# A change to a kernel

A Trainium2 kernel in raw Bass. Each change is traced through the code before it is run; then its result is given, and at the end why.

## The inputs

From the reference program:

~~~python
kernel_name = 'mk_dlrm_tower_d1_rec_r8_09a21f'
~~~

The reference program's inputs, by name, type and shape:

~~~text
dense_ctx: float32 [1024, 16]
ids: int32 [1024, 32]
tbl_0: float32 [1000, 64]
tbl_1: float32 [1000, 64]
tbl_2: float32 [12500, 64]
tbl_3: float32 [1250, 64]
tbl_4: float32 [125000, 64]
tbl_5: float32 [125000, 64]
tbl_6: float32 [1000, 64]
tbl_7: float32 [1250, 64]
tbl_8: float32 [125000, 64]
tbl_9: float32 [1000, 64]
tbl_10: float32 [12500, 64]
tbl_11: float32 [12500, 64]
tbl_12: float32 [1000, 64]
tbl_13: float32 [1250, 64]
tbl_14: float32 [1250, 64]
tbl_15: float32 [1250, 64]
tbl_16: float32 [12500, 64]
tbl_17: float32 [12500, 64]
tbl_18: float32 [1250, 64]
tbl_19: float32 [1000, 64]
tbl_20: float32 [1250, 64]
tbl_21: float32 [12500, 64]
tbl_22: float32 [12500, 64]
tbl_23: float32 [1000, 64]
tbl_24: float32 [1250, 64]
tbl_25: float32 [1250, 64]
tbl_26: float32 [12500, 64]
tbl_27: float32 [1000, 64]
tbl_28: float32 [1000, 64]
tbl_29: float32 [1000, 64]
tbl_30: float32 [1000, 64]
tbl_31: float32 [1000, 64]
W_top1: float32 [512, 512]
b_top1: float32 [512]
W_top2: float32 [512, 256]
b_top2: float32 [256]
W_top3: float32 [256, 1]
L0_rec_W: float32 [496, 64, 64]
~~~

## The kernel

This version passes the check below.

~~~python
from contextlib import ExitStack
import numpy as np
import concourse.bass as bass
from concourse import mybir
ALU = mybir.AluOpType
ACT = mybir.ActivationFunctionType
AX = mybir.AxisListType
F32 = mybir.dt.float32
P = 128
B = 1024
F = 32
D = 64
FP = F // 2
BANK = 512
QB = 256
QT = QB // P
TILES = B // P
UNITS = [(0, 1), (1, 2), (3, 2), (5, 2), (7, 1)]
LAST = len(UNITS) - 1
NPAIR = F * (F - 1) // 2
NCTX = 16
CHUNKS = 4
SUMS = 64
H1, H2 = 512, 256
MLP_SUMS = H1 // P + H2 // P + 1
RING = 3
LAG = 2
TURN = 8
COLUMN_PRODS = 6
ROW_PRODS = 5
FIRST_BATCHES = [2, 1, 1, 1, 1, 1, 1, 2, 2, 2, 2]
LAST_BATCHES = [4, 2, 2, 2, 2, 2, 1, 1]
MLP_STAGES = [("zT", 0), ("layer1", 0), ("layer1", 1), ("layer1", 2), ("layer1", 3), ("layer2", 0), ("layer2", 1), ("layer3", 0)]
MLP_APART = 6
X_WAIT, MLP_WAIT = 8, 24
NARROW, WORK, OWN, SUM, SET, TRANSPOSE, LAYER, SWITCH, RELOAD = 0.69, 0.85, 1.85, 0.2, 0.15, 0.12, 1.72, 0.1, 0.12
MULTIPLY, ROWSUM_DVE, ROWSUM_ACT, ROWSUM_POOL, COPY, RELU, SIGNAL = 1.26, 1.3, 3.9, 4.8, 0.6, 0.47, 0.12
GATHER_FIRST, GATHER, LANDING, W_FIRST, W_PAIR = 3.5, 1.25, 6.0, 6.0, 0.1
ACT_SLACK, DVE_SLACK, MARGIN, NEAR, POOL_AFTER = 0.5, 1.0, 0.6, 0.3, 4
def first_pair(i):
    return sum(F - 1 - a for a in range(i))
def pair(i, j):
    return first_pair(i) + j - i - 1
def w_base(m):
    return sum(F - 2 * a for a in range(m))
W_COLUMNS = w_base(FP)
def row_chunks(m):
    return [] if m > 10 else {3: [12, 8], 2: [12, 7], 1: [12, 8], 0: [12, 7]}.get(m, [12])
def column_groups(m):
    return [k for k in range(m + 1, FP) if not any(c <= k < c + 4 for c in row_chunks(m))]
ROW_UNITS = [(m, c) for m in range(FP - 1, -1, -1) for c in row_chunks(m)]
def tiles(u):
    return UNITS[u][1]
def make_slots():
    slots, single = [], None
    for m in range(FP - 1, -1, -1):
        ks = column_groups(m)
        if m % 8 == 0:
            slots.append(m)
        if len(ks) % 2:
            if single is None:
                single = (m, ks[-1])
            else:
                slots.append((single, (m, ks[-1])))
                single = None
            ks = ks[:-1]
        slots += [((m, k), (m, k + 1)) for k in reversed(ks[::2])]
    return slots
SLOTS = make_slots()
def least_field(x):
    return min(m for m, k in x[2]) if x[0] == "columns" else x[3] if x[0] == "rows" else x[2]
def make_work():
    columns, rows = [], []
    for u in range(len(UNITS)):
        columns += [("own", u, slot) if isinstance(slot, int) else ("columns", u, slot) for slot in SLOTS]
        rows += [("rows", u, t, m, c) for m, c in ROW_UNITS for t in range(tiles(u))]
    return columns, rows
def by_rows(x):
    return x[0] == "rows"
COLUMN_PIECES, ROW_PIECES = [[sum(x[1] < u for x in pieces) for u in range(len(UNITS) + 1)] for pieces in make_work()]
GATHERS = 2 * FP * TILES
AHEAD, APART, LAG = 44, 1.02, 4
FIRST_AHEAD, FIRST_APART = 16, 0.5
W1_BEFORE = [96, 100, 104, 108]
def first_gather(u, m):
    return 2 * FP * UNITS[u][0] + 2 * tiles(u) * (FP - 1 - m)
WITHIN = [sum(x[1] == 0 and least_field(x) >= FP - n for pieces in make_work() for x in pieces) for n in range(FP + 1)]
def pieces_before(g):
    n = int(max((g - AHEAD) * APART, (g - FIRST_AHEAD) * FIRST_APART if g < 2 * FP else 0))
    if g // 2 - LAG <= FP:
        n = min(n, WITHIN[max(0, g // 2 - LAG)])
    return max(0, n)
def z_row(v):
    return 32 * (v % 4) + 2 * (v % SUMS // 4)
def w1_rows():
    index = np.zeros((P, CHUNKS), np.int32)
    for a, slot in enumerate(SLOTS):
        if isinstance(slot, int):
            for g in range(4):
                for r in (0, 1):
                    m = slot + 2 * g + 1 - r
                    index[z_row(2 * a + g // 2) + r, g % 2] = pair(2 * m, 2 * m + 1)
            continue
        for half, (m, k) in enumerate(slot):
            for odd in (0, 1):
                for j in (0, 1):
                    index[z_row(2 * a + odd) + j, half] = pair(2 * m + odd, 2 * k + j)
    of = np.zeros(2 * P, np.int32)
    for n, (m, c) in enumerate(ROW_UNITS):
        for odd in (0, 1):
            for j in range(8):
                of[16 * n + 8 * odd + j] = pair(2 * m + odd, 2 * c + j)
    of[2 * P - NCTX:] = NPAIR + np.arange(NCTX)
    index[:, 2:] = of.reshape(2, P).T
    return index
def make_batches():
    batches = []
    for u in range(len(UNITS)):
        m = FP
        for n in {0: FIRST_BATCHES, LAST: LAST_BATCHES}.get(u, [2] * (FP // 2)):
            batches.append((u, list(range(m - 1, m - 1 - n, -1))))
            m -= n
    return batches
class Order:
    def __init__(self):
        self.columns, self.rows = make_work()
        self.batches = make_batches()
        self.plan, self.work = [], []
        self.pe = self.dve = self.act = self.pool = self.bank = 0.0
        self.fill, self.held, self.x_work = None, False, 0
        self.end, self.gathered = [], []
        self.left = [0.0] * RING
        self.column_work, self.row_work, self.waiting = [], [], []
        self.row_end, self.sum_end, self.z_end = {}, {}, {}
        self.sums = self.batch = 0
        self.x_ready = {}
        self.mlp, self.stage, self.mlp_ready, self.mlp_work = 0, 0, 0.0, -99
        self.w_ready, t = {}, W_FIRST
        for m in range(FP - 1, -1, -1):
            t += (2 * (F - 1 - 2 * m) - 1) * W_PAIR
            self.w_ready[m] = t
    def done(self, u):
        return len(self.column_work) >= COLUMN_PIECES[u + 1] and len(self.row_work) >= ROW_PIECES[u + 1]
    def landed(self, u, m):
        last = first_gather(u, m) + 2 * tiles(u) - 1
        return self.gathered[last] + LANDING if self.gathers_until(last + 1) else None
    def gathers_until(self, end):
        while len(self.gathered) < end:
            g = len(self.gathered)
            begin = self.gathered[-1] if g else GATHER_FIRST
            if g in W1_BEFORE:
                begin += GATHER
            for u in range(2, len(UNITS)):
                if g == first_gather(u, FP - 1):
                    if not self.done(u - 2):
                        return False
                    begin = max(begin, max(e for e, x in zip(self.end, self.work) if x[1] <= u - 2) + SIGNAL)
            n = pieces_before(g)
            if n > len(self.end):
                return False
            if n:
                begin = max(begin, self.end[n - 1] + SIGNAL)
            self.gathered.append(begin + GATHER)
        return True
    def on_pe(self, what, begin, length):
        late = begin > self.pe + 0.01
        self.pe = max(begin, self.pe) + (SWITCH if what != self.fill else RELOAD if late else 0) + length
        self.fill = what
    def on_act(self, length):
        self.act = max(self.act, self.pe + SIGNAL) + length
        return self.act
    def by_act(self, n):
        self.act = max(self.act, self.end[self.row_work[n]] + SIGNAL) + ROWSUM_ACT
        self.row_end[n] = self.act
        self.plan += [("rowsum0", self.row_work[n]), ("rowsum1", self.row_work[n])]
    def by_dve(self, n):
        self.dve = max(self.dve, self.end[self.row_work[n]] + SIGNAL) + ROWSUM_DVE
        self.row_end[n] = self.dve
        self.plan.append(("rowsum", self.row_work[n]))
    def by_pool(self, n):
        self.pool = max(self.pool, self.end[self.row_work[n]] + SIGNAL) + ROWSUM_POOL
        self.row_end[n] = self.pool
        self.plan.append(("poolsum", self.row_work[n]))
    def sum_rows(self, now, limit):
        gathered = self.landed(LAST, 0)
        while self.waiting:
            ready = self.end[self.row_work[self.waiting[0]]] + SIGNAL
            if max(self.act, ready) <= now + ACT_SLACK:
                self.by_act(self.waiting.pop(0))
            elif gathered is not None and max(self.pool, gathered - POOL_AFTER, ready) <= now + ACT_SLACK:
                self.by_pool(self.waiting.pop(0))
            elif max(self.dve, ready) + ROWSUM_DVE <= limit + DVE_SLACK:
                self.by_dve(self.waiting.pop(0))
            else:
                return
    def force_rows(self):
        n = self.waiting.pop(0)
        ready = self.end[self.row_work[n]] + SIGNAL
        (self.by_dve if max(self.dve, ready) + ROWSUM_DVE <= max(self.act, ready) + ROWSUM_ACT else self.by_act)(n)
    def x_candidate(self):
        if self.batch < len(self.batches) and not self.held:
            q, fields = self.batches[self.batch]
            rows = self.landed(q, fields[-1])
            if rows is not None:
                return max(rows, self.bank) + SIGNAL
        return None
    def sum_candidate(self):
        a = self.sums // 2
        if a + TURN // 2 > len(self.column_work) or self.end[self.column_work[a + TURN // 2 - 1]] + SIGNAL > self.pe + NEAR:
            return None
        i = self.sums // SUMS
        if i and self.sums % SUMS == SUMS - TURN and (self.mlp, self.stage) < (i - 1, 5):
            return None
        return max(self.pe, self.z_end[i - 1] + SIGNAL) if self.sums % SUMS == 0 and i else self.pe
    def mlp_candidate(self):
        u = self.mlp
        if u > LAST or u == LAST and self.stage:
            return None
        what, n = MLP_STAGES[self.stage]
        if what == "zT":
            pieces = ROW_PIECES[u + 1]
            if len(self.row_work) < pieces or any(r < pieces for r in self.waiting):
                return None
            ready = max(self.row_end[r] for r in range(pieces))
        elif (what, n) == ("layer1", 0):
            if u not in self.z_end or not self.gathers_until(W1_BEFORE[-1] + 1):
                return None
            ready = max(self.z_end[u], self.mlp_ready, self.gathered[W1_BEFORE[-1]] + LANDING)
        else:
            ready = self.mlp_ready
        if n % 2 == 0 and what != "zT":
            if len(self.work) - self.mlp_work < MLP_APART and len(self.work) < len(self.columns) + len(self.rows):
                return None
            ready = max(ready, self.bank)
        return max(ready + SIGNAL + NEAR, self.pe)
    def column_candidate(self):
        n = len(self.column_work)
        if n == len(self.columns) or n >= COLUMN_PRODS and 2 * (n - COLUMN_PRODS) + 1 not in self.sum_end:
            return None
        kind, q, of = self.columns[n]
        ms = [m for m, k in of] if kind == "columns" else range(of, of + 8)
        if (q, min(ms)) not in self.x_ready:
            return None
        ready = max(self.x_ready[q, min(ms)], self.left[len(self.work) % RING]) + SIGNAL
        return max([self.pe, ready] + [self.w_ready[m] for m in ms])
    def row_candidate(self):
        n = len(self.row_work)
        if n == len(self.rows):
            return None
        q, m = self.rows[n][1], least_field(self.rows[n])
        a = len(self.column_work)
        if (q, m) not in self.x_ready or a < len(self.columns) and q > self.columns[a][1] + 1 \
                or q - 2 > self.mlp or q - 2 == self.mlp and self.stage == 0:
            return None
        ready = max(self.x_ready[q, m], self.left[len(self.work) % RING]) + SIGNAL
        if n >= ROW_PRODS:
            if n - ROW_PRODS not in self.row_end:
                return None
            ready = max(ready, self.row_end[n - ROW_PRODS] - WORK)
        return max(self.pe, ready, self.w_ready[m])
    def take_x(self, begin):
        q, fields = self.batches[self.batch]
        self.on_pe("x", begin, SET + tiles(q) * len(fields) * TRANSPOSE)
        self.plan.append(("x", self.batch))
        self.bank = self.on_act(COPY)
        for m in fields:
            self.x_ready[q, m] = self.bank
        self.batch += 1
    def take_sum(self, begin):
        self.on_pe("sum", begin, TURN * SUM * tiles(self.sums // SUMS) / QT)
        for v in range(self.sums, self.sums + TURN):
            self.plan.append(("sum", v))
            self.sum_end[v] = self.pe
        self.sums += TURN
        if self.sums % SUMS == 0:
            self.z_end[self.sums // SUMS - 1] = self.on_act(COPY)
    def take_mlp(self, begin):
        what, n = MLP_STAGES[self.stage]
        layer = LAYER * tiles(self.mlp) / QT
        self.on_pe("x", begin, {"zT": SET + 4 * TRANSPOSE, "layer3": layer / 2}.get(what, layer))
        self.plan.append((what, self.mlp if what == "zT" else (self.mlp, n)))
        self.held = what not in ("zT", "layer3") and n % 2 == 0
        if not self.held:
            self.bank = self.mlp_ready = self.on_act(COPY if what in ("zT", "layer3") else 2 * RELU)
            self.mlp_work = len(self.work)
        else:
            self.mlp_ready = self.pe
        self.stage += 1
        if self.stage == len(MLP_STAGES):
            self.mlp, self.stage = self.mlp + 1, 0
    def take_work(self, x, begin):
        share = 1 if by_rows(x) else tiles(x[1]) / QT
        length = (OWN if x[0] == "own" else WORK) * share
        self.on_pe(x[0] == "own", begin, length)
        self.sum_rows(max(begin, self.pe - length), self.pe + SIGNAL)
        w, n = len(self.work), len(self.row_work)
        begin = max(self.dve, self.pe + SIGNAL)
        if by_rows(x) and n >= ROW_PRODS:
            begin = max(begin, self.row_end[n - ROW_PRODS])
        self.dve = begin + (2 if x[0] == "own" else 1) * (MULTIPLY if share == 1 else NARROW)
        self.work.append(x)
        self.end.append(self.dve)
        self.left[w % RING] = self.dve
        self.plan.append(("work", w))
        if by_rows(x):
            self.waiting.append(n)
            self.row_work.append(w)
        else:
            self.column_work.append(w)
    def place(self, x, taken, until):
        u = x[1]
        return u + (taken - until[u]) / (until[u + 1] - until[u])
    def next(self):
        found = {"x": self.x_candidate(), "sum": self.sum_candidate(), "mlp": self.mlp_candidate(),
                 "row": self.row_candidate(), "column": self.column_candidate()}
        found = {what: begin for what, begin in found.items() if begin is not None}
        if not found:
            if self.waiting:
                self.force_rows()
                return True
            return False
        delay = {what: begin + (MARGIN if what == "x" else 0) for what, begin in found.items()}
        soon = max(self.pe + NEAR / 2, min(delay.values()) + NEAR / 6)
        found = {what: begin for what, begin in found.items() if delay[what] <= soon}
        work = "row" in found or "column" in found
        if work and self.fill not in ("sum", "x"):
            if len(self.work) - self.x_work < X_WAIT and self.batch > len(FIRST_BATCHES):
                found.pop("x", None)
            if len(self.work) - self.mlp_work < MLP_WAIT:
                found.pop("mlp", None)
        if "x" in found:
            self.take_x(found["x"])
            self.x_work = len(self.work)
        elif "sum" in found:
            self.take_sum(found["sum"])
        elif "mlp" in found:
            self.take_mlp(found["mlp"])
        else:
            a, n = len(self.column_work), len(self.row_work)
            if "row" in found and ("column" not in found or self.place(self.rows[n], n, ROW_PIECES)
                                   <= self.place(self.columns[a], a, COLUMN_PIECES)):
                self.take_work(self.rows[n], found["row"])
            else:
                self.take_work(self.columns[a], found["column"])
        return True
def make_plan():
    order = Order()
    while order.next():
        pass
    plan = order.plan
    assert len(order.work) == COLUMN_PIECES[-1] + ROW_PIECES[-1]
    if ("zT", LAST) not in plan:
        plan.append(("zT", LAST))
    plan += [("layer1", (LAST, n)) for n in range(4)] + [("layer2", (LAST, n)) for n in range(2)] + [("layer3", (LAST, 0))]
    for n in (0, 1):
        first = next(w for w, x in enumerate(order.work) if x[0] == "own" and x[2] == 8 - 8 * n)
        plan.insert(plan.index(("work", first - 3)), ("wT", n))
    return plan, order.work, order.batches
def dlrm_tower(nc, dense_ctx, ids, tables, W, W1, b1, W2, b2, W3, w1_index, out):
    plan, work, batches = make_plan()
    ctx = ExitStack()
    with ctx:
        def sb(name, shape, dt=F32):
            return ctx.enter_context(nc.sbuf_tensor(name, shape, dt))
        def sem(name):
            return ctx.enter_context(nc.semaphore(name))
        ids_sb = sb("ids_sb", [P, TILES, F], mybir.dt.int32)
        w1_index_sb = sb("w1_index_sb", [P, CHUNKS], mybir.dt.int32)
        rows = sb("rows", [P, 2 * QT, F * D])
        w_sb = sb("w_sb", [P, W_COLUMNS, D])
        X = sb("X", [P, 2 * FP, QB])
        column_products = sb("column_products", [P, COLUMN_PRODS, 2, BANK])
        row_products = sb("row_products", [P, ROW_PRODS, 2, BANK])
        ident = sb("ident", [P, P])
        ones_window = sb("ones_window", [P, 62])
        z_nat = sb("z_nat", [P, 2 * QT, 2 * P])
        z = sb("z", [P, CHUNKS, QB])
        h1 = sb("h1", [P, H1 // P, QB])
        h2 = sb("h2", [P, H2 // P, QB])
        y = sb("y", [1, QB])
        w1_sb = sb("w1_sb", [P, CHUNKS, H1])
        w2_sb = sb("w2_sb", [P, H1 // P, H2])
        w3_sb = sb("w3_sb", [P, H2 // P])
        b1_sb = sb("b1_sb", [P, H1 // P])
        b2_sb = sb("b2_sb", [P, H2 // P])
        left = ctx.enter_context(nc.psum_tensor("left", [P, RING, 2, BANK], F32))
        turned = ctx.enter_context(nc.psum_tensor("turned", [P, BANK], F32))
        z_sum = ctx.enter_context(nc.psum_tensor("z_sum", [P, BANK], F32))
        ids_loaded = sem("ids_loaded")
        index_loaded = sem("index_loaded")
        context_loaded = [sem(f"context_loaded{b}") for b in (0, 1)]
        w1_loaded = sem("w1_loaded")
        mlp_loaded = sem("mlp_loaded")
        w_loaded = [sem(f"w_loaded{m}") for m in range(FP)]
        rows_gathered = [[sem(f"rows_gathered{b}_{m}") for m in range(FP)] for b in (0, 1)]
        ident_zeroed = sem("ident_zeroed")
        ident_ready = sem("ident_ready")
        window_ready = sem("window_ready")
        transposed = sem("transposed")
        copied = sem("copied")
        projected = sem("projected")
        multiplied = sem("multiplied")
        dve_summed = sem("dve_summed")
        act_summed = sem("act_summed")
        pool_summed = sem("pool_summed")
        halved = sem("halved")
        summed = sem("summed")
        z_copied = sem("z_copied")
        layer_summed = sem("layer_summed")
        layer_copied = sem("layer_copied")
        y_stored = sem("y_stored")
        slot, freed = {}, []
        turn, turn_freed = {}, []
        copies = {}
        for what, n in plan:
            if what == "work":
                slot[what, n] = len(freed)
                freed.append((multiplied, n + 1))
            elif what in ("x", "zT", "wT"):
                turn[what, n] = len(turn_freed)
                copies[what, n] = len(copies) + 1
                turn_freed.append((copied, len(copies)))
            elif what in ("layer1", "layer2") and n[0] == LAST and n[1] % 2 == 0:
                slot[what, n[1]] = len(freed)
                freed.append((layer_copied, MLP_SUMS * LAST + {"layer1": n[1] + 2, "layer2": 6}[what]))
            elif what in ("layer1", "layer2") and n[1] % 2 == 0 or what == "layer3":
                turn[what, n] = len(turn_freed)
                turn_freed.append((layer_copied, MLP_SUMS * n[0] + {"layer1": n[1] + 2, "layer2": 6, "layer3": 7}[what]))
        def claim(eng, n):
            if n >= RING:
                eng.wait_ge(*freed[n - RING])
            return n % RING
        def claim_turned(eng, n):
            if n:
                eng.wait_ge(*turn_freed[n - 1])
        x_ready = {(q, m): copies["x", n] for n, (q, fields) in enumerate(batches) for m in fields}
        columns_before, rows_before = [], []
        for x in work:
            n = len(columns_before)
            columns_before.append(sum(not by_rows(a) for a in work[:n]))
            rows_before.append(sum(by_rows(a) for a in work[:n]))
        row_work = [w for w, x in enumerate(work) if by_rows(x)]
        dve_sums = [n for what, n in plan if what == "rowsum"]
        act_sums = [n for what, n in plan if what == "rowsum1"]
        pool_sums = [n for what, n in plan if what == "poolsum"]
        work_of_unit = [max(w + 1 for w, x in enumerate(work) if x[1] <= u) for u in range(len(UNITS))]
        def wait_row_sums(eng, n):
            last = row_work[n - 1]
            for by, pieces in ((dve_summed, dve_sums), (act_summed, act_sums), (pool_summed, pool_sums)):
                done = sum(w <= last for w in pieces)
                if done:
                    eng.wait_ge(by, done)
        def z_nat_free(eng, q):
            if q >= 2:
                eng.wait_ge(transposed, copies["zT", q - 2])
        rows_until = [16 * 2 * sum(tiles(v) for v in range(u % 2, u + 1, 2)) for u in range(len(UNITS))]
        def columns_of(u):
            return P * tiles(u)
        block = ctx.enter_context(nc.Block())
        @block.sync
        def _(sp):
            sp.dma_start(ids_sb[:, :, :], ids.rearrange("(t p) f -> p t f", p=P)).then_inc(ids_loaded, 16)
            for m in range(FP - 1, -1, -1):
                for i in (2 * m, 2 * m + 1):
                    if i < F - 1:
                        a, pairs, odd = first_pair(i), F - 1 - i, i % 2
                        column = w_base(m) + 1 + odd
                        sp.dma_start(w_sb[D * odd:D * odd + D, column:column + pairs, :],
                                     W[a:a + pairs].rearrange("p d e -> d p e")).then_inc(w_loaded[m], 16)
                if m == FP // 2:
                    sp.dma_start(w1_index_sb[:, :], w1_index).then_inc(index_loaded, 16)
            def load_context(u):
                first, n = UNITS[u]
                slot = 2 * (u % 2)
                sp.dma_start(z_nat[:, slot:slot + n, 2 * P - NCTX:],
                             dense_ctx[P * first:P * (first + n), :].rearrange("(t p) f -> p t f", p=P)).then_inc(context_loaded[u % 2], 16)
            load_context(0)
            load_context(1)
            sp.dma_start(w2_sb[:, :, :], W2.rearrange("(c p) n -> p c n", p=P)).then_inc(mlp_loaded, 16)
            with nc.allow_non_contiguous_dma(reason="a few hundred words"):
                sp.dma_start(w3_sb[:, :], W3.rearrange("(c p) n -> p (c n)", p=P)).then_inc(mlp_loaded, 16)
                sp.dma_start(b1_sb[:, :], b1.rearrange("(c p) -> p c", p=P)).then_inc(mlp_loaded, 16)
                sp.dma_start(b2_sb[:, :], b2.rearrange("(c p) -> p c", p=P)).then_inc(mlp_loaded, 16)
            for u, (first, n) in enumerate(UNITS):
                sp.wait_ge(layer_copied, MLP_SUMS * (u + 1))
                sp.dma_start(out[P * first:P * (first + n), :].rearrange("b o -> o b"), y[:, 0:P * n]).then_inc(y_stored, 16)
                if u + 2 <= LAST:
                    load_context(u + 2)
            sp.wait_ge(y_stored, 16 * len(UNITS))
        @block.gpsimd
        def _(pool):
            nc.gpsimd.memset(ident[:, :], 0.0).then_inc(ident_zeroed, 1)
            pool.wait_ge(ident_zeroed, 1)
            nc.gpsimd.affine_select(out=ident[:, :], in_=ident[:, :], compare_op=ALU.not_equal, fill=1.0, base=0,
                                    pattern=[[-1, P]], channel_multiplier=1).then_inc(ident_ready, 1)
            pool.wait_ge(ids_loaded, 16)
            for u, (first, tiles_of_u) in enumerate(UNITS):
                if u >= 2:
                    pool.wait_ge(multiplied, work_of_unit[u - 2])
                for m in range(FP - 1, -1, -1):
                    for n in range(2 * tiles_of_u):
                        t, f, g = n // 2, 2 * m + n % 2, first_gather(u, m) + n
                        if g in W1_BEFORE:
                            c = W1_BEFORE.index(g)
                            if c == 0:
                                pool.wait_ge(index_loaded, 16)
                            pool.indirect_dma_start(
                                out=w1_sb[:, c, :], out_offset=None, in_=W1,
                                in_offset=bass.IndirectOffsetOnAxis(ap=w1_index_sb[:, c:c + 1], axis=0),
                            ).then_inc(w1_loaded, 16)
                        before = pieces_before(g)
                        if before:
                            pool.wait_ge(multiplied, before)
                        pool.indirect_dma_start(
                            out=rows[:, u % 2 * QT + t, f * D:(f + 1) * D], out_offset=None, in_=tables[f],
                            in_offset=bass.IndirectOffsetOnAxis(ap=ids_sb[:, first + t, f:f + 1], axis=0),
                        ).then_inc(rows_gathered[u % 2][m], 16)
            halvings = 0
            for what, w in plan:
                if what == "poolsum":
                    x, n = work[w], rows_before[w]
                    pool.wait_ge(multiplied, w + 1)
                    z_nat_free(pool, x[1])
                    column = 16 * ROW_UNITS.index(x[3:5])
                    of = row_products[:, n % ROW_PRODS, :, :].rearrange("p o (j d) -> p (o j) d", d=D)
                    d = D // 2
                    while d:
                        to = of[:, :, 0:d] if d > 1 else z_nat[:, x[1] % 2 * QT + x[2], column:column + 16].unsqueeze(2)
                        ins = nc.gpsimd.tensor_tensor(to, of[:, :, 0:d], of[:, :, d:2 * d], ALU.add)
                        if d > 1:
                            halvings += 1
                            ins.then_inc(halved, 1)
                            pool.wait_ge(halved, halvings)
                        d //= 2
                    ins.then_inc(pool_summed, 1)
        @block.vector
        def _(dve):
            nc.vector.memset(ones_window[:, :], 0.0).then_inc(window_ready, 1)
            dve.wait_ge(window_ready, 1)
            nc.vector.memset(ones_window[0:D, 30:31], 1.0).then_inc(window_ready, 1)
            nc.vector.memset(ones_window[D:P, 31:32], 1.0).then_inc(window_ready, 1)
            def multiply(w):
                dve.wait_ge(projected, w + 1)
                x, s = work[w], slot["work", w] % RING
                q = x[1]
                if not by_rows(x):
                    a, c = columns_before[w], columns_of(q)
                    to, of = [bank[:, :, 0:2 * c].rearrange("p o (g b) -> p o g b", b=c)
                              for bank in (column_products[:, a % COLUMN_PRODS, :, :], left[:, s, :, :])]
                    if a >= COLUMN_PRODS:
                        dve.wait_ge(summed, 2 * (a - COLUMN_PRODS + 1))
                    if x[0] == "own":
                        for r in (0, 1):
                            part, n = slice(D * r, D * r + D), q % 2 * FP + x[2] + 1 - r
                            ins = nc.vector.tensor_tensor(to[part], of[part],
                                                          X[part, n:n + 7:2, 0:c].rearrange("p (o g) b -> p o g b", o=2), ALU.mult)
                        ins.then_inc(multiplied, 1)
                        return
                    (m, k), (m2, k2) = x[2]
                    n = q % 2 * FP + k
                    fields = X[:, n:n + 1 + (k2 != k), 0:c].unsqueeze(1).to_broadcast([P, 2, 2, c])
                    nc.vector.tensor_tensor(to, of, fields, ALU.mult).then_inc(multiplied, 1)
                    return
                n = rows_before[w]
                if n >= ROW_PRODS:
                    wait_row_sums(dve, n - ROW_PRODS + 1)
                t, c = q % 2 * QT + x[2], x[4]
                nc.vector.tensor_tensor(row_products[:, n % ROW_PRODS, :, :], left[:, s, :, :],
                                        rows[:, t:t + 1, 2 * D * c:2 * D * (c + 4)].to_broadcast([P, 2, BANK]),
                                        ALU.mult).then_inc(multiplied, 1)
            def row_sum(w):
                x, n = work[w], rows_before[w]
                dve.wait_ge(multiplied, w + 1)
                z_nat_free(dve, x[1])
                column = 16 * ROW_UNITS.index(x[3:5])
                nc.vector.tensor_reduce(z_nat[:, x[1] % 2 * QT + x[2], column:column + 16],
                                        row_products[:, n % ROW_PRODS, :, :].rearrange("p o (j d) -> p (o j) d", d=D),
                                        AX.X, ALU.add).then_inc(dve_summed, 1)
            for what, n in plan:
                if what == "work":
                    multiply(n)
                elif what == "rowsum":
                    row_sum(n)
        @block.scalar
        def _(act):
            def copy_x(n):
                q, fields = batches[n]
                act.wait_ge(transposed, copies["x", n])
                if q >= 2:
                    act.wait_ge(multiplied, work_of_unit[q - 2])
                a, b = q % 2 * FP + fields[-1], q % 2 * FP + fields[0] + 1
                c = columns_of(q)
                ins = nc.scalar.activation(X[:, a:b, 0:c], turned[:, 0:c * (b - a)].rearrange("p (k b) -> p k b", b=c), ACT.Copy)
                ins.then_inc(copied, 1)
            def copy_wT(n):
                act.wait_ge(transposed, copies["wT", n])
                for i, m in enumerate(range(15 - 8 * n, 7 - 8 * n, -2)):
                    ins = nc.scalar.activation(w_sb[D:P, w_base(m) + 1, :], turned[0:D, D * i:D * (i + 1)], ACT.Copy)
                ins.then_inc(copied, 1)
            def row_sum(w, o):
                x, n = work[w], rows_before[w]
                act.wait_ge(multiplied, w + 1)
                z_nat_free(act, x[1])
                for j in range(8):
                    tile, column = x[1] % 2 * QT + x[2], 16 * ROW_UNITS.index(x[3:5]) + 8 * o + j
                    product = row_products[:, n % ROW_PRODS, o, j * D:(j + 1) * D]
                    ins = nc.scalar.activation(product, product, ACT.Copy, accum_out=z_nat[:, tile, column:column + 1])
                if o:
                    ins.then_inc(act_summed, 1)
            def z_free(q):
                if q:
                    act.wait_ge(layer_summed, MLP_SUMS * (q - 1) + H1 // P)
            def copy_z_sum(q):
                act.wait_ge(summed, SUMS * (q + 1))
                z_free(q)
                c = columns_of(q)
                nc.scalar.activation(z[:, 0:2, 0:c], z_sum[:, 0:2 * c].rearrange("p (c b) -> p c b", b=c),
                                     ACT.Copy).then_inc(z_copied, 1)
            def copy_zT(q):
                act.wait_ge(transposed, copies["zT", q])
                z_free(q)
                c = columns_of(q)
                nc.scalar.activation(z[:, 2:4, 0:c], turned[:, 0:2 * c].rearrange("p (c b) -> p c b", b=c),
                                     ACT.Copy).then_inc(copied, 1)
            def relu(what, q, n):
                act.wait_ge(mlp_loaded, 64)
                c = columns_of(q)
                bank = left[:, slot[what, n // 2 * 2] % RING, n % 2, 0:c] if q == LAST else turned[:, n % 2 * c:n % 2 * c + c]
                to, bias, sums = (h1, b1_sb, n + 1) if what == "layer1" else (h2, b2_sb, H1 // P + n + 1)
                if q < LAST:
                    sums += 1 - n % 2
                act.wait_ge(layer_summed, MLP_SUMS * q + sums)
                nc.scalar.activation(to[:, n, 0:c], bank, ACT.Relu, bias=bias[:, n:n + 1]).then_inc(layer_copied, 1)
            for what, n in plan:
                if what == "x":
                    copy_x(n)
                elif what == "wT":
                    copy_wT(n)
                elif what in ("rowsum0", "rowsum1"):
                    row_sum(n, what == "rowsum1")
                elif what == "sum" and n % SUMS == SUMS - 1:
                    copy_z_sum(n // SUMS)
                elif what == "zT":
                    copy_zT(n)
                elif what in ("layer1", "layer2") and n[1] % 2:
                    relu(what, n[0], n[1] - 1)
                    relu(what, *n)
                elif what == "layer3":
                    act.wait_ge(layer_summed, MLP_SUMS * (n[0] + 1))
                    if n[0]:
                        act.wait_ge(y_stored, 16 * n[0])
                    c = columns_of(n[0])
                    nc.scalar.activation(y[:, 0:c], turned[0:1, 0:c], ACT.Copy).then_inc(layer_copied, 1)
        @block.tensor
        def _(pe):
            def transpose_x(n):
                q, fields = batches[n]
                if n == 0:
                    pe.wait_ge(ident_ready, 1)
                for m in fields:
                    pe.wait_ge(rows_gathered[q % 2][m], rows_until[q])
                claim_turned(pe, turn["x", n])
                for m in fields:
                    for t in range(tiles(q)):
                        column = columns_of(q) * (m - fields[-1]) + P * t
                        ins = nc.tensor.transpose(turned[:, column:column + P],
                                                  rows[:, q % 2 * QT + t, 2 * D * m:2 * D * (m + 1)], ident[:, :])
                ins.then_inc(transposed, 1)
            def transpose_w(n):
                claim_turned(pe, turn["wT", n])
                for i, m in enumerate(range(15 - 8 * n, 7 - 8 * n, -2)):
                    pe.wait_ge(w_loaded[m], 32 if m < FP - 1 else 16)
                    ins = nc.tensor.transpose(turned[0:D, D * i:D * (i + 1)], w_sb[0:D, w_base(m) + 1, :], ident[0:D, 0:D])
                ins.then_inc(transposed, 1)
            def transpose_z(q):
                pe.wait_ge(context_loaded[q % 2], 16 * (q // 2 + 1))
                wait_row_sums(pe, ROW_PIECES[q + 1])
                claim_turned(pe, turn["zT", q])
                for c in (0, 1):
                    for t in range(tiles(q)):
                        column = columns_of(q) * c + P * t
                        ins = nc.tensor.transpose(turned[:, column:column + P], z_nat[:, q % 2 * QT + t, P * c:P * c + P], ident[:, :])
                ins.then_inc(transposed, 1)
            def weights(odd, m, k, n):
                column = w_base(m) + 2 * (k - m)
                return w_sb[D * odd:D * odd + D, column:column + n, :].rearrange("p a e -> p (a e)")
            def project(w):
                x = work[w]
                q, s = x[1], claim(pe, slot["work", w])
                pe.wait_ge(copied, x_ready[q, least_field(x)])
                if q == 0:
                    for m in [m for m, k in x[2]] if x[0] == "columns" else [x[3]] if x[0] == "rows" else range(x[2], x[2] + 8):
                        pe.wait_ge(w_loaded[m], 32 if m < FP - 1 else 16)
                width = columns_of(q)
                if x[0] == "columns":
                    for g, (m, k) in enumerate(x[2]):
                        for odd in (0, 1):
                            ins = nc.tensor.matmul(left[:, s, odd, width * g:width * (g + 1)], weights(odd, m, k, 2),
                                                   X[D * odd:D * odd + D, q % 2 * FP + m, 0:width], start=True, stop=True)
                elif x[0] == "rows":
                    t, m, c = x[2:]
                    for odd in (0, 1):
                        ins = nc.tensor.matmul(left[:, s, odd, :], X[D * odd:D * odd + D, q % 2 * FP + m, P * t:P * (t + 1)],
                                               weights(odd, m, c, 8), start=True, stop=True)
                else:
                    pe.wait_ge(copied, copies["wT", 1 - x[2] // 8])
                    for g in range(4):
                        for o in (0, 1):
                            m, part, to = x[2] + 2 * g + o, slice(D * o, D * o + D), slice(D - D * o, P - D * o)
                            ins = nc.tensor.matmul(left[to, s, g // 2, g % 2 * width:(g % 2 + 1) * width], w_sb[part, w_base(m) + 1, :],
                                                   X[part, q % 2 * FP + m, 0:width], start=True, stop=True)
                ins.then_inc(projected, 1)
            def reduce(v):
                w = column_work[v // 2]
                if v == 0:
                    pe.wait_ge(window_ready, 3)
                pe.wait_ge(multiplied, w + 1)
                if v % SUMS == 0 and v:
                    pe.wait_ge(z_copied, v // SUMS)
                r, t, width = v % 4, v % SUMS // 4, columns_of(v // SUMS)
                nc.tensor.matmul(z_sum[32 * r:32 * r + 32, 0:2 * width], ones_window[:, 30 - 2 * t:62 - 2 * t],
                                 column_products[:, v // 2 % COLUMN_PRODS, v % 2, 0:2 * width],
                                 start=(t == 0), stop=(t == SUMS // 4 - 1)).then_inc(summed, 1)
            def layer1(q, n):
                pe.wait_ge(w1_loaded, 16 * CHUNKS)
                pe.wait_ge(copied, copies["zT", q])
                pe.wait_ge(z_copied, q + 1)
                width = columns_of(q)
                if q == LAST:
                    use = slot["layer1", n // 2 * 2]
                    bank = left[:, claim(pe, use) if n % 2 == 0 else use % RING, n % 2, 0:width]
                else:
                    if n % 2 == 0:
                        claim_turned(pe, turn["layer1", (q, n)])
                    bank = turned[:, n % 2 * width:n % 2 * width + width]
                for c in (2, 3, 0, 1):
                    ins = nc.tensor.matmul(bank, w1_sb[:, c, n * P:(n + 1) * P], z[:, c, 0:width], start=(c == 2), stop=(c == 1))
                ins.then_inc(layer_summed, 1)
            def layer2(q, n):
                if n and q == LAST:
                    return
                halves = (0, 1) if q == LAST else (n,)
                width = columns_of(q)
                pe.wait_ge(mlp_loaded, 64)
                if q == LAST:
                    s = claim(pe, slot["layer2", 0])
                    banks = [left[:, s, half, 0:width] for half in (0, 1)]
                else:
                    if n == 0:
                        claim_turned(pe, turn["layer2", (q, n)])
                    banks = [turned[:, half * width:(half + 1) * width] for half in (0, 1)]
                for c in range(H1 // P):
                    if n == 0:
                        pe.wait_ge(layer_copied, MLP_SUMS * q + c + 1)
                    for half in halves:
                        ins = nc.tensor.matmul(banks[half], w2_sb[:, c, half * P:(half + 1) * P],
                                               h1[:, c, 0:width], start=(c == 0), stop=(c == H1 // P - 1))
                        if c == H1 // P - 1:
                            ins.then_inc(layer_summed, 1)
            def layer3(q):
                claim_turned(pe, turn["layer3", (q, 0)])
                width = columns_of(q)
                for c in range(H2 // P):
                    pe.wait_ge(layer_copied, MLP_SUMS * q + H1 // P + c + 1)
                    ins = nc.tensor.matmul(turned[0:1, 0:width], w3_sb[:, c:c + 1], h2[:, c, 0:width],
                                           start=(c == 0), stop=(c == H2 // P - 1))
                ins.then_inc(layer_summed, 1)
            column_work = [w for w, x in enumerate(work) if not by_rows(x)]
            for what, n in plan:
                if what == "x":
                    transpose_x(n)
                elif what == "work":
                    project(n)
                elif what == "sum":
                    reduce(n)
                elif what == "zT":
                    transpose_z(n)
                elif what == "wT":
                    transpose_w(n)
                elif what == "layer1":
                    layer1(*n)
                elif what == "layer2":
                    layer2(*n)
                elif what == "layer3":
                    layer3(n[0])
def kernel(**inputs):
    import concourse.bacc as _bacc
    from concourse.bass_utils import run_bass_kernel_spmd as _run
    nc = _bacc.Bacc("TRN2", target_bir_lowering=False, num_devices=1)
    arrays = {}
    def given(name, a):
        a = np.ascontiguousarray(a)
        arrays[f"in_{name}_dram"] = a
        return nc.dram_tensor(f"in_{name}_dram", a.shape, mybir.dt.from_np(a.dtype), kind="ExternalInput").ap()
    tables = [given(f"tbl_{f}", inputs[f"tbl_{f}"]) for f in range(F)]
    args = [given(n, inputs[n]) for n in ("L0_rec_W", "W_top1", "b_top1", "W_top2", "b_top2", "W_top3")]
    ctx_and_ids = [given(n, inputs[n]) for n in ("dense_ctx", "ids")]
    index = given("w1_rows", w1_rows())
    out = nc.dram_tensor("out_0_dram", (B, 1), F32, kind="ExternalOutput").ap()
    dlrm_tower(nc, *ctx_and_ids, tables, *args, index, out)
    r = _run(nc, [arrays], core_ids=[0])
    return r.results[0]["out_0_dram"]
~~~

## The check

Each version is built for the chip and then run in the instruction-level simulator with its race detector on. The run must end, and the outputs must be finite and agree with the reference within bounds. A version can fail by a data race, a semaphore race, a deadlock, NaN or inf, wrong values, a read of memory that it has not written, or a refusal by the build. The simulator fills memory that was never written with NaN and refuses most reads of bytes that still belong to an earlier tile.

## Change 1, to the kernel above

~~~diff
--- before.py
+++ after.py
@@ -33,6 +33,7 @@
 MLP_STAGES = [("zT", 0), ("layer1", 0), ("layer1", 1), ("layer1", 2), ("layer1", 3), ("layer2", 0), ("layer2", 1), ("layer3", 0)]
 MLP_APART = 6
 X_WAIT, MLP_WAIT = 8, 24
+LEAD = 0.1
 NARROW, WORK, OWN, SUM, SET, TRANSPOSE, LAYER, SWITCH, RELOAD = 0.69, 0.85, 1.85, 0.2, 0.15, 0.12, 1.72, 0.1, 0.12
 MULTIPLY, ROWSUM_DVE, ROWSUM_ACT, ROWSUM_POOL, COPY, RELU, SIGNAL = 1.26, 1.3, 3.9, 4.8, 0.6, 0.47, 0.12
 GATHER_FIRST, GATHER, LANDING, W_FIRST, W_PAIR = 3.5, 1.25, 6.0, 6.0, 0.1
@@ -338,7 +339,7 @@
         else:
             a, n = len(self.column_work), len(self.row_work)
             if "row" in found and ("column" not in found or self.place(self.rows[n], n, ROW_PIECES)
-                                   <= self.place(self.columns[a], a, COLUMN_PIECES)):
+                                   <= self.place(self.columns[a], a, COLUMN_PIECES) + (LEAD if self.rows[n][1] == LAST else 0)):
                 self.take_work(self.rows[n], found["row"])
             else:
                 self.take_work(self.columns[a], found["column"])
@@ -349,8 +350,12 @@
         pass
     plan = order.plan
     assert len(order.work) == COLUMN_PIECES[-1] + ROW_PIECES[-1]
+    end = plan.index(("work", len(order.work) - 1))
+    sums = [x for x in plan[end:] if x[0] == "sum"]
+    plan = [x for x in plan if x not in sums]
     if ("zT", LAST) not in plan:
         plan.append(("zT", LAST))
+    plan += [("early", n) for n in range(4)] + sums
     plan += [("layer1", (LAST, n)) for n in range(4)] + [("layer2", (LAST, n)) for n in range(2)] + [("layer3", (LAST, 0))]
     for n in (0, 1):
         first = next(w for w, x in enumerate(order.work) if x[0] == "own" and x[2] == 8 - 8 * n)
@@ -420,10 +425,13 @@
                 turn[what, n] = len(turn_freed)
                 copies[what, n] = len(copies) + 1
                 turn_freed.append((copied, len(copies)))
-            elif what in ("layer1", "layer2") and n[0] == LAST and n[1] % 2 == 0:
-                slot[what, n[1]] = len(freed)
-                freed.append((layer_copied, MLP_SUMS * LAST + {"layer1": n[1] + 2, "layer2": 6}[what]))
-            elif what in ("layer1", "layer2") and n[1] % 2 == 0 or what == "layer3":
+            elif what == "early" and n % 2 == 0:
+                slot["layer1", n] = len(freed)
+                freed.append((layer_copied, MLP_SUMS * LAST + n + 2))
+            elif what == "layer2" and n == (LAST, 0):
+                slot["layer2", 0] = len(freed)
+                freed.append((layer_copied, MLP_SUMS * LAST + 6))
+            elif what in ("layer1", "layer2") and n[0] < LAST and n[1] % 2 == 0 or what == "layer3":
                 turn[what, n] = len(turn_freed)
                 turn_freed.append((layer_copied, MLP_SUMS * n[0] + {"layer1": n[1] + 2, "layer2": 6, "layer3": 7}[what]))
         def claim(eng, n):
@@ -459,7 +467,9 @@
         block = ctx.enter_context(nc.Block())
         @block.sync
         def _(sp):
-            sp.dma_start(ids_sb[:, :, :], ids.rearrange("(t p) f -> p t f", p=P)).then_inc(ids_loaded, 16)
+            by_tile = ids.rearrange("(t p) f -> p t f", p=P)
+            n = tiles(0)
+            sp.dma_start(ids_sb[:, 0:n, :], by_tile[:, 0:n, :]).then_inc(ids_loaded, 16)
             for m in range(FP - 1, -1, -1):
                 for i in (2 * m, 2 * m + 1):
                     if i < F - 1:
@@ -467,6 +477,8 @@
                         column = w_base(m) + 1 + odd
                         sp.dma_start(w_sb[D * odd:D * odd + D, column:column + pairs, :],
                                      W[a:a + pairs].rearrange("p d e -> d p e")).then_inc(w_loaded[m], 16)
+                if m == FP - 2:
+                    sp.dma_start(ids_sb[:, n:, :], by_tile[:, n:, :]).then_inc(ids_loaded, 16)
                 if m == FP // 2:
                     sp.dma_start(w1_index_sb[:, :], w1_index).then_inc(index_loaded, 16)
             def load_context(u):
@@ -495,6 +507,8 @@
                                     pattern=[[-1, P]], channel_multiplier=1).then_inc(ident_ready, 1)
             pool.wait_ge(ids_loaded, 16)
             for u, (first, tiles_of_u) in enumerate(UNITS):
+                if u == 1:
+                    pool.wait_ge(ids_loaded, 32)
                 if u >= 2:
                     pool.wait_ge(multiplied, work_of_unit[u - 2])
                 for m in range(FP - 1, -1, -1):
@@ -721,21 +735,25 @@
                 nc.tensor.matmul(z_sum[32 * r:32 * r + 32, 0:2 * width], ones_window[:, 30 - 2 * t:62 - 2 * t],
                                  column_products[:, v // 2 % COLUMN_PRODS, v % 2, 0:2 * width],
                                  start=(t == 0), stop=(t == SUMS // 4 - 1)).then_inc(summed, 1)
-            def layer1(q, n):
+            def layer1(q, n, chunks, begins, ends):
                 pe.wait_ge(w1_loaded, 16 * CHUNKS)
-                pe.wait_ge(copied, copies["zT", q])
-                pe.wait_ge(z_copied, q + 1)
+                if 2 in chunks:
+                    pe.wait_ge(copied, copies["zT", q])
+                if 0 in chunks:
+                    pe.wait_ge(z_copied, q + 1)
                 width = columns_of(q)
                 if q == LAST:
                     use = slot["layer1", n // 2 * 2]
-                    bank = left[:, claim(pe, use) if n % 2 == 0 else use % RING, n % 2, 0:width]
+                    bank = left[:, claim(pe, use) if begins and n % 2 == 0 else use % RING, n % 2, 0:width]
                 else:
                     if n % 2 == 0:
                         claim_turned(pe, turn["layer1", (q, n)])
                     bank = turned[:, n % 2 * width:n % 2 * width + width]
-                for c in (2, 3, 0, 1):
-                    ins = nc.tensor.matmul(bank, w1_sb[:, c, n * P:(n + 1) * P], z[:, c, 0:width], start=(c == 2), stop=(c == 1))
-                ins.then_inc(layer_summed, 1)
+                for c in chunks:
+                    ins = nc.tensor.matmul(bank, w1_sb[:, c, n * P:(n + 1) * P], z[:, c, 0:width],
+                                           start=(begins and c == chunks[0]), stop=(ends and c == chunks[-1]))
+                if ends:
+                    ins.then_inc(layer_summed, 1)
             def layer2(q, n):
                 if n and q == LAST:
                     return
@@ -777,8 +795,10 @@
                     transpose_z(n)
                 elif what == "wT":
                     transpose_w(n)
+                elif what == "early":
+                    layer1(LAST, n, [2, 3], True, False)
                 elif what == "layer1":
-                    layer1(*n)
+                    layer1(*n, *(([0, 1], False, True) if n[0] == LAST else ([2, 3, 0, 1], True, True)))
                 elif what == "layer2":
                     layer2(*n)
                 elif what == "layer3":
~~~

### Trace

1. The diff in order.
 - `LEAD = 0.1`: planner constant.
 - `next`: rows of unit LAST (4) may go ahead of columns. It alters work order, and so ring slots.
 - `make_plan`: `sum` entries after the last work move behind `zT` and four new `early` entries.
 - `slot`/`turn` maps: `early` 0 and 2 take ring slots of `left`, and layer2 of LAST takes one.
 - Sync: the `ids_sb` load splits into tile 0 and tiles 1..7, both incrementing `ids_loaded` by 16. The second is issued after the W loads of m = 14.
 - Pool: `wait_ge(ids_loaded, 16)` stays and `wait_ge(ids_loaded, 32)` is added at u = 1.
 - `layer1`: split into chunks [2, 3] and [0, 1] for LAST; dispatch passes the flags.

2. LEAD. Can rows taken early break a dependence? `row_candidate` still requires `x_ready`, `row_end` of row n-5, and for q = 4 `q - 2 > self.mlp` false, with stage past zT if mlp is 2. Thus the z_nat slot of unit 2 has been transposed in the plan, and `z_nat_free` waits for it. The gather thresholds `pieces_before(g)` are counted against the simulated `self.end`, whatever the order. `WITHIN` concerns unit 0 only, where LEAD adds 0. `work_of_unit[u-2]` reaches unit 2 at most, while LEAD touches unit 4. `by_pool` needs `landed(LAST, 0)`, so every gather is already satisfied by taken work. No cycle appears.

3. Moved sums. Could a work need a sum that now stands later? `end` is the index of the last work, and only sums at or after it move. `column_candidate` asks that `2*(n-6)+1` be in `sum_end`, so each sum a column's multiply needs was planned before that column, hence before `end`. The last columns' sums are needed only by z_sum. Could a unit-3 sum move behind unit-3 layer1? Columns n of unit 4 from its sixth on already required unit 3's last sum, so it precedes. Tuples are unique, so the filter removes exactly those. The plan tail is early 0..3, sums, layer1 0..3, layer2, layer3.

4. Ring slots. Let N be the work count. `early` 0 gets index N, `early` 2 gets N+1, layer2 gets N+2. Claims wait on `freed[N-3]`, `freed[N-2]`, `freed[N-1]`, the multiplies of the last three works. `freed` for N and N+1 carry layer_copied 28+2 = 30 and 28+4 = 32, which nobody claims after. `early` 1 and 3 reuse the slot with bank `n % 2`. Layer1 late passes `begins` False, so `use % RING` without a new claim. `relu` reads `slot["layer1", n // 2 * 2]`, keys 0 and 2, both set. The `turn` map excludes LAST for layer1 and layer2, and layer3 retains its entry. This closes.

5. Accumulation across the sums. Does a start in between clear an open group? For n = 0 and 1 the banks are `left[:, s, 0]` and `left[:, s, 1]`, distinct 2 KiB banks; n = 2 and 3 use the next slot. Each has one start, at chunk 2. The intervening `reduce` matmuls write `z_sum`, another bank, and the Trainium skill's PSUM page limits the clear to the bank written. Layer1 late adds chunks 0 and 1 to the set bits. layer_summed increments only at chunk 1, so its counts stay 7 per unit.

6. Chunk data. Early reads z[2:4] after `copied >= copies["zT", 4]`. `copy_z_sum(4)` later writes z[0:2], disjoint. Its `z_free(4)` waits for layer_summed 7*3+4 = 25, earlier work by unit 3. Late waits `z_copied >= 5`. On ACT `copy_zT(4)` precedes `copy_z_sum(4)` and waits for row sums only through PE, which do not need z_sum. No deadlock.

7. The `ids_sb` split. tiles(0) = 1, so the first DMA writes `ids_sb[:, 0:1, :]` and the second `ids_sb[:, 1:, :]`. Unit 0 gathers index `first + t` = 0; units 1 onward use tiles 1..7, after the wait for 32. Bytes and totals match. The inner `n` of `load_context` is local, so the slice `n:` is 1: in both.

8. Is the wait for 16 met by the first load only? The Sync queue issues ids (tile 0), then W for m = 15 (i = 30), then two W loads for m = 14, then ids (rest). No `wait_ge` stands between them on that queue, so both ids loads can be in flight together, each posting 16 to `ids_loaded`. Pool does `pool.wait_ge(ids_loaded, 16)` once and then reads tile 0.
 The Trainium skill's DMA page says completion is not FIFO per issuing engine, and that with two DMAs in flight on one semaphore a wait can pass on increments of the later one before the first has fully landed; it asks for one semaphore per in-flight slot. So 16 can be a mixture, for instance 10 of the first and 6 of the second.

9. Does the rest of the kernel contain the same shape with an ordering? `w_loaded[m]` waits for 32 (or 16 for m = 15), the full total. `mlp_loaded` waits for 64, `w1_loaded` for 64, both totals. `context_loaded[b]` gets its second load only after layer_copied of the unit that consumed the first. `y_stored` is waited by ACT before the copy that lets the next store issue. Before the change `ids_loaded` had one DMA. The partial wait for 16 with an unordered second incrementer is new, and no line orders the second load after Pool's wait. The suspicion stands.

10. Weighing. The plan, PSUM and chunk changes close. The one open place is `ids_loaded`: a wait at 16 which either DMA's increments can meet. It arises at the start, before any gather, and follows from program structure rather than a rare schedule. The forecast is a semaphore race reported on `ids_loaded`; a read of unlanded tile-0 ids would be its consequence. The remaining doubt is whether the detector treats two loads from one queue as ordered.

Verdict before the run: it fails with a semaphore race (chance of passing: 17 in 100).

### Result

The version failed with a semaphore race.

~~~text
SemaphoreRace: SP (I-56) increments semaphore 100:ids_loaded from 16 to 32 and is not ordered after Pool (I-115)'s wait for it >= 16, which can be met by SP (I-52) (incremented it to 16) and also by this update: on hardware the wait may pass after either.
~~~

## Trying a fix

Step 8 found it: I-52 is the tile-0 load, I-56 the load of tiles 1..7, and I-115 is Pool's wait for 16. Both increment `ids_loaded` with no order between them. The second load needs its own semaphore, which keeps the early start.

~~~diff
--- before.py
+++ after.py
@@ -393,4 +393,5 @@
         z_sum = ctx.enter_context(nc.psum_tensor("z_sum", [P, BANK], F32))
         ids_loaded = sem("ids_loaded")
+        other_ids_loaded = sem("other_ids_loaded")
         index_loaded = sem("index_loaded")
         context_loaded = [sem(f"context_loaded{b}") for b in (0, 1)]
@@ -479,5 +480,5 @@
                                      W[a:a + pairs].rearrange("p d e -> d p e")).then_inc(w_loaded[m], 16)
                 if m == FP - 2:
-                    sp.dma_start(ids_sb[:, n:, :], by_tile[:, n:, :]).then_inc(ids_loaded, 16)
+                    sp.dma_start(ids_sb[:, n:, :], by_tile[:, n:, :]).then_inc(other_ids_loaded, 16)
                 if m == FP // 2:
                     sp.dma_start(w1_index_sb[:, :], w1_index).then_inc(index_loaded, 16)
@@ -509,5 +510,5 @@
             for u, (first, tiles_of_u) in enumerate(UNITS):
                 if u == 1:
-                    pool.wait_ge(ids_loaded, 32)
+                    pool.wait_ge(other_ids_loaded, 16)
                 if u >= 2:
                     pool.wait_ge(multiplied, work_of_unit[u - 2])
~~~

Each semaphore now receives one load's 16 and is waited on for that full 16, so neither wait can be met by the other load. One more semaphore stays below the 256 on the core, of which some are reserved, and Sync never waits on Pool before issuing the second load. The remaining risk is a fault hidden so far in the moved sums or in the split accumulation in `left`, but steps 3 to 6 hold on a recount. Chance of passing: 90 in 100.

The patched version deadlocked.

~~~text
DeadlockException: Deadlock detected!
simulate(): machine quiescent with 14 timeline(s) still parked — deadlock:
  Core 0: PE is stuck at I-6817 (Matmult, kernel.py:754): z_copied (Sem167) is 4 and must be >= 5. Everything found on this core that adds to it has run; ACT I-3866 (Activation, kernel.py:632) is the last in program order.
  Core 0: SP is stuck at I-104 (DMACopy, kernel.py:499): layer_copied (Sem169) is 28 and must be >= 35. ACT I-4062 (Activation, kernel.py:648) would add 1, but ACT is stuck at it; 6 more instructions would add to it.
  Core 0: PL is stuck at I-6864 (EventSemaphore, just after kernel.py:544): barrier_Pool_Activation_PE_DVE_SP_gather (Sem96) is 1 and must be >= 4. ACT I-6855 (Drain, just after kernel.py:668) would add 1, but comes 14 instructions after I-4062, where ACT is stuck; 2 more instructions would add to it.
[cut]
~~~

### A second try, on top of the first

The first fault is gone, and one it hid now shows. PE's wait needs `z_copied` 5. Only four adders exist, ACT I-3866 the last, so `copy_z_sum(4)` was never emitted: ("sum", 319) is not in the plan. After a last column, `sum_candidate` compares `end + SIGNAL`, at least pe + 0.12 + 0.69 + 0.12, with pe + 0.3 and returns None. If `zT` of LAST is already planned and no row waits, `found` is empty and `next` returns False. `LEAD` likely set this off by moving rows, and thus `zT`, ahead of the last columns. `make_plan` only moves planned sums. It must append those from `order.sums` to 64 * 5; that place leaves the planned order as it is.

~~~diff
--- before.py
+++ after.py
@@ -353,4 +353,5 @@
     end = plan.index(("work", len(order.work) - 1))
     sums = [x for x in plan[end:] if x[0] == "sum"]
+    sums += [("sum", v) for v in range(order.sums, SUMS * len(UNITS))]
     plan = [x for x in plan if x not in sums]
     if ("zT", LAST) not in plan:
~~~

All 320 sums now stand once and in order, so ACT emits `copy_z_sum(4)` and `z_copied` reaches 5. The appended sums wait only for multiplies, all planned earlier; each column's multiply already has the sum that frees its buffer planned before it, so no cycle arises. Unit 3's layers are done, as `layer_copied` 28 shows. What remains is a fault in the tail that the missing sums hid, such as the split accumulation, which holds on a recount. Chance of passing: 91 in 100.

The patched version passed the check.

The run confirms the pair of repairs, though not on a chip. Both faults are cured without added order, and the overlap and `LEAD` stay. No run tested `LEAD` alone, and no printed plan shows how many sums were missing. The first forecast's "steps 3 to 6 hold on a recount" is false: step 6's "No deadlock" rested on a planned last sum. `make_plan` still asserts only the work count, so a check for 320 sums belongs there.

## Why change 1 failed

Two rules decide the case. First, a wait for at least a count must not be reachable by an increment that is ordered neither after the wait nor after the increments it counted. The message reports an increment that breaks this rule, and the Trainium skill's DMA page gives the reason: completion is not in order per issuing engine. Before the change a single load incremented `ids_loaded`, which protected the wait.

Second, every count that a wait expects needs an instruction that produces it. `layer1` expects one `z_copied` per unit, and ACT emits that copy only at a unit's last `sum` entry. The planner's loop ends when `next` finds nothing to do. It checks readiness against its modelled `self.pe`, so an entry that is merely not ready yet can be dropped for good, and the assert in `make_plan` counts works alone. The original kernel passed, so its plan held the last sum. `LEAD` is the change's only edit that alters the planner's choices, and `make_plan` adds back every sum that it removes, so by the code `LEAD` exposed the gap, though no run isolates it.

A chip could be harmed by the first fault: early engine completions of a later DMA can fill the count of an earlier one, leaving stale bytes, here indices for the gathers. That was not run for this kernel.

The trace in hindsight. Step 8 decided the first fault: it set the wait for 16 against two unordered increments of 16, and counted the three W loads between them correctly. Step 9 rightly found that the `w_loaded`, `mlp_loaded` and `w1_loaded` waits are for full totals (32 or 16, 64, 64).

The second fault was missed. Step 3 showed that the sums which works need were planned before `end` and do not move, but took it for granted that the planner had placed every sum. Step 6's "No deadlock" built on that, and the deadlock after the first try refutes it. Step 10's "The plan, PSUM and chunk changes close" was therefore false of the plan, and its "The one open place is `ids_loaded`" was too narrow. The first result settles step 10's doubt: the detector does not treat two loads from one queue as ordered for this wait. The patched version passed once the missing sums were appended.

To carry over. When a change makes two DMAs increment the same semaphore, as a split load can, check whether any wait is for less than the full total while the later load can already be in flight. Issue order on one queue does not order their completions. When a change alters a planner's choices, check also that its loop cannot stop with entries unplanned that a later wait counts on.
